# A change to a kernel

A Trainium2 kernel in raw Bass. Each change is traced through the code before it is run; then its result is given, and at the end why.

## The inputs

The reference program's inputs, by name, type and shape:

~~~text
x: float32 [4, 256, 128]
ctx_512: float32 [4, 256, 64]
L0_attn_in_w_cls: float32 [384, 128]
L0_attn_in_b_cls: float32 [384]
L0_attn_out_w_cls: float32 [128, 128]
L0_attn_out_b_cls: float32 [128]
L0_attn_in_w_loc: float32 [384, 128]
L0_attn_in_b_loc: float32 [384]
L0_attn_out_w_loc: float32 [128, 128]
L0_attn_out_b_loc: float32 [128]
L0_xattn_Wk: float32 [128, 128]
L0_xattn_bk: float32 [128]
L0_xattn_Wq: float32 [128, 128]
L0_xattn_bq: float32 [128]
L0_xattn_Wv: float32 [128, 128]
L0_xattn_bv: float32 [128]
L0_xattn_Wck: float32 [64, 128]
L0_xattn_bck: float32 [128]
L0_xattn_Wcq: float32 [128, 128]
L0_xattn_bcq: float32 [128]
L0_xattn_Wcv: float32 [64, 128]
L0_xattn_bcv: float32 [128]
L0_xattn_Wp: float32 [128, 128]
L0_xattn_bp: float32 [128]
L0_ffn_norm_weight: float32 [128]
L0_ffn_router_weight: float32 [16, 128]
L0_ffn_router_bias: float32 [16]
L0_ffn_fc1_weight: float32 [16, 512, 128]
L0_ffn_fc1_bias: float32 [16, 512]
L0_ffn_fc2_weight: float32 [16, 128, 512]
L0_ffn_fc2_bias: float32 [16, 128]
L1_attn_w_ln_z: float32 [128, 128]
L1_attn_b_ln_z: float32 [128]
L1_attn_w_dt: float32 [128, 128]
L1_attn_b_dt: float32 [128]
L1_attn_w_y: float32 [128, 128]
L1_attn_b_y: float32 [128]
L1_attn_w_yact: float32 [128, 128]
L1_attn_b_yact: float32 [128]
L1_attn_h0: float32 [128]
L1_attn_w_fc: float32 [512, 128]
L1_attn_b_fc: float32 [512]
L1_attn_w_fcact: float32 [512, 128]
L1_attn_b_fcact: float32 [512]
L1_attn_w_out: float32 [128, 512]
L1_attn_b_out: float32 [128]
L1_attn_g_sio: float32 [128]
L1_attn_g_ffn: float32 [128]
L1_xattn_Wq: float32 [128, 128]
L1_xattn_bq: float32 [128]
L1_xattn_Wk: float32 [64, 128]
L1_xattn_bk: float32 [128]
L1_xattn_Wv: float32 [64, 128]
L1_xattn_bv: float32 [128]
L1_xattn_Wo: float32 [128, 128]
L1_xattn_bo: float32 [128]
L1_ffn_Wr: float32 [128, 8]
L1_ffn_W1: float32 [8, 128, 192]
L1_ffn_W2: float32 [8, 192, 128]
L1_ffn_W3: float32 [8, 128, 192]
~~~

## The kernel

This version passes the check below. Parts that the changes do not touch are left out, as marked.

~~~python
import concourse.bass as bass
from concourse import mybir
from contextlib import ExitStack
F32 = mybir.dt.float32
BF16 = mybir.dt.bfloat16
U32 = mybir.dt.uint32
ALU = mybir.AluOpType
ACT = mybir.ActivationFunctionType
AX = mybir.AxisListType
BATCH, SEQ, D = 4, 256, 128
CTX_D = 64
HEADS, HD = 16, 8
WIN = 16
P = 128
TILES = BATCH * SEQ // P
TOK = BATCH * SEQ
QT = SEQ // P
E0, F0 = 16, 512
CAP = TOK // E0
PAIRS = E0 // 2
FT = F0 // P
E1, F1 = 8, 192
HT = E1 * F1 // P
# ... lines 24 to 27 left out
LN_EPS, MOE_EPS, RMS_EPS = 1e-5, 1e-5, 1e-6
# ... lines 29 to 55 left out
def memory(nc, ctx):
# ... lines 57 to 61 left out
    def sb(name, shape, dt=F32):
        return ctx.enter_context(nc.sbuf_tensor(name, shape, dt))
    m.sb = sb
# ... lines 65 to 78 left out
    m.arena = sb("arena", [P, 20480])
    a = m.arena
    bf = lambda lo, n: a[:, lo:lo + n].bitcast(BF16)
# ... lines 82 to 86 left out
    m.ident = sb("ident", [P, P])
    m.identb = sb("identb", [P, P], BF16)
# ... lines 89 to 92 left out
    m.eps = sb("eps", [P, 4])
# ... lines 94 to 101 left out
    m.hid = sb("hid", [P, 2, 512])
# ... lines 103 to 106 left out
    m.stats = sb("stats", [P, TILES, 6])
    m.mv = sb("mv", [P, TILES, 2])
    m.rstd = sb("rstd", [P, TILES])
    m.veps = sb("veps", [P, TILES])
# ... lines 111 to 122 left out
def chain(engine, sem):
    count = [0]
    def link(ins):
        count[0] += 1
        ins.then_inc(sem, 1)
        engine.wait_ge(sem, count[0])
    return link
def prelude(nc, m, dram):
    with ExitStack() as ctx:
        m.pre_sems = []
        def sem(n):
            m.pre_sems.append(nc.alloc_semaphore("pre_" + n))
            return m.pre_sems[-1]
        sb = lambda n, s, d=F32: ctx.enter_context(nc.sbuf_tensor("pre_" + n, s, d))
        in_w, in_x, in_c, in_fc, in_res = sem("in_w"), sem("in_x"), sem("in_c"), sem("in_fc"), sem("in_res")
        fc_in = m.fc_loaded
        const, dchain, achain = sem("const"), sem("dchain"), sem("achain")
        s_k, s_ke, s_v, s_ve, s_q, s_qe, s_sc, s_nm, s_ex, s_pn = [sem(n) for n in (
            "k", "ke", "v", "ve", "q", "qe", "sc", "nm", "ex", "pn")]
        s_pt, s_pte, s_cx, s_cxe, s_o = [sem(n) for n in ("pt", "pte", "cx", "cxe", "o")]
        scaled = sem("scaled")
# ... lines 144 to 156 left out
        B = m.bank
# ... lines 158 to 173 left out
        def _(pool):
# ... lines 175 to 181 left out
            def select(t, keep, fill, base, cm, pattern):
                step(g.affine_select(out=t, in_=t, compare_op=keep, fill=fill, base=base,
                                     pattern=pattern, channel_multiplier=cm))
# ... lines 185 to 215 left out
        def _(pe):
# ... lines 217 to 222 left out
            t.matmul(B[4][:, 0:BATCH], w128(m, "cls_q"), m.xT[0][:, 0:TOK:SEQ], start=True, stop=True).then_inc(s_q, 1)
# ... lines 224 to 232 left out
            for i in range(TILES):
                t.transpose(B[7][:, i * HEADS:(i + 1) * HEADS], pc[:, i // 2, (i % 2) * P:(i % 2 + 1) * P],
                            m.ident[0:HEADS, 0:HEADS]).then_inc(s_pt, 1)
# ... lines 236 to 246 left out
        def _(act):
# ... lines 248 to 262 left out
            s.copy(rd[:, :], den[:, :]).then_inc(s_ex, 1)
        @block.vector
        def _(dve):
# ... lines 266 to 269 left out
            v.tensor_tensor(qblk[:, :, :], hmask[:, :].unsqueeze(1).broadcast_to([P, BATCH, HEADS]),
                            q4[:, :].unsqueeze(2).broadcast_to([P, BATCH, HEADS]), ALU.mult).then_inc(s_qe, 1)
            dve.wait_ge(in_c, 32)
            for c in range(2):
                dve.wait_ge(s_v, 4 * c + 4)
                v.tensor_tensor(vc[:, 4 * c:4 * c + 4, :], B[2 + c][:, :].rearrange("p (t e) -> p t e", e=D),
                                row(m, "cls_v").unsqueeze(1).broadcast_to([P, 4, D]), ALU.add).then_inc(s_ve, 1)
# ... lines 277 to 284 left out
            v.tensor_tensor(pc[:, :, :], pc[:, :, :], negm[:, :].unsqueeze(2).broadcast_to([HEADS, BATCH, SEQ]),
                            ALU.mult).then_inc(s_pn, 1)
# ... lines 287 to 291 left out
            v.tensor_reduce(cc[:, :], cx[:, :, :], AX.X, ALU.add).then_inc(s_cxe, 1)
# ... lines 293 to 311 left out
def attention_pipeline(nc, m, jobs, tag, max_banks):
# ... lines 313 to 315 left out
    B = m.bank
# ... lines 317 to 330 left out
    with ExitStack() as ctx:
        sem = lambda n: m.ctx.enter_context(nc.semaphore(tag + n))
        m0_full, m0_read, m1_full, m1_read = sem("m0_full"), sem("m0_read"), sem("m1_full"), sem("m1_read")
        stack = [sem(f"stack{i}") for i in range(3)]
        shift = [sem(f"shift{i}") for i in range(3)]
        high_in, split, v_in = sem("high_in"), sem("split"), sem("v_in")
        max_mm, max_read, scores, exps, pv_done = sem("max_mm"), sem("max_read"), sem("scores"), sem("exps"), sem("pv_done")
        nm_split, nm_rem, nmT_in = sem("nm_split"), sem("nm_rem"), sem("nmT_in")
        ot_in, y_ready, yT_in, x1_ready, x1T_in = sem("ot_in"), sem("y_ready"), sem("yT_in"), sem("x1_ready"), sem("x1T_in")
        dchain, res_ready, var_ready, rstd_ready, veps_ready = sem("dchain"), sem("res_ready"), sem("var_ready"), sem("rstd_ready"), sem("veps_ready")
        cleared, ones_in = sem("cleared"), sem("ones_in")
# ... lines 342 to 355 left out
        def _(sp):
            for n, j in enumerate(jobs):
# ... lines 358 to 366 left out
                parts = m.qkl[n % 2]
                terms = [(0, 0), (0, 1), (0, 2), (1, 0), (1, 1), (2, 0)]
                for part in range(3):
                    if part:
                        sp.wait_ge(split, 3 * n + (1 if part == 1 else 3))
                    for term, (ql, kl) in enumerate(terms):
                        rows = slice(HD * term, HD * term + HD)
                        if ql == part:
                            sp.dma_start(q[rows, :, :], parts[:, part, 0:SEQ]).then_inc(stack[buf], 16)
                        if kl == part:
                            sp.dma_start(k[rows, :, :], parts[:, part, SEQ:2 * SEQ]).then_inc(stack[buf], 16)
# ... lines 378 to 382 left out
        def _(pool):
            g = nc.gpsimd
            g.memset(m.arena[32:64, 6144:12288], 0.0).then_inc(cleared, 1)
            g.memset(m.arena[64:68, 6144:12288], BF16_ONES).then_inc(cleared, 1)
            pool.wait_ge(cleared, 4)
            for slot in range(slots):
                n = at(slot, S_SPLIT)
                if n is not None:
                    j = jobs[n]
                    pool.wait_ge(high_in, n + 1)
                    src, parts = m.qk32[n % 2], m.qkl[n % 2]
                    g.tensor_tensor(parts[:, 1, :], src[:, :], parts[:, 0, :], ALU.subtract).then_inc(split, 1)
                    pool.wait_ge(split, 3 * n + 1)
                    g.tensor_tensor(m.rem[:, :], src[:, :], parts[:, 0, :], ALU.subtract).then_inc(split, 1)
                    pool.wait_ge(split, 3 * n + 2)
                    g.tensor_tensor(parts[:, 2, :], m.rem[:, :], parts[:, 1, :], ALU.subtract).then_inc(split, 1)
                    pool.wait_ge(split, 3 * n + 3)
                    if j.out:
# ... lines 401 to 403 left out
                        g.tensor_tensor(m.xres[:, t, :], j.out["x"][:, t, :],
                                        row(m, j.out["bias"]).unsqueeze(1).broadcast_to([P, QT, D]),
                                        ALU.add).then_inc(res_ready, 1)
                        pool.wait_ge(res_ready, out_no[n] + 1)
                n = at(slot, S_SHIFT - 2)
                if n is not None:
# ... lines 410 to 412 left out
                    x, parts = m.nmax[n % 2], m.nml[n % 2]
                    g.tensor_copy(parts[:, :, 0:HEADS], x[:, :, :]).then_inc(nm_split, 1)
                    pool.wait_ge(nm_split, 2 * n + 1)
                    g.tensor_tensor(parts[:, :, HEADS:2 * HEADS], x[:, :, :], parts[:, :, 0:HEADS],
                                    ALU.subtract).then_inc(nm_split, 1)
                    pool.wait_ge(nm_split, 2 * n + 2)
                n = at(slot, S_OUT + 2)
                if n is not None and jobs[n].out:
                    i = out_no[n]
                    pool.wait_ge(var_ready, i + 1)
                    g.tensor_scalar(m.veps[:, 0:QT], m.mv[:, 0:QT, 1], LN_EPS, None, ALU.add).then_inc(veps_ready, 1)
                    pool.wait_ge(veps_ready, i + 1)
                    g.tensor_tensor(m.rstd[:, 0:QT], m.veps[:, 0:QT], m.eps[:, 0:1].broadcast_to([P, QT]),
                                    ALU.pow).then_inc(rstd_ready, 1)
                    pool.wait_ge(rstd_ready, i + 1)
        @block.tensor
        def _(pe):
            t = nc.tensor
            for slot in range(slots):
# ... lines 432 to 463 left out
                if n is not None:
# ... lines 465 to 468 left out
                    for k in range(QT):
                        lo = j.b * SEQ + k * P
# ... lines 471 to 480 left out
                if n is not None:
# ... lines 482 to 484 left out
                    for q in range(QT):
                        for g in range(2):
                            c = 2 * q + g
                            ins = t.transpose(M0[:, c * P:(c + 1) * P], m.ot[:, g, q * P:(q + 1) * P], m.ident[:, :])
                    ins.then_inc(m0_full, 1)
                n = at(slot, S_YT)
                if n is not None and jobs[n].out:
# ... lines 492 to 494 left out
                    for q in range(QT):
                        ins = t.transpose(M0[:, q * P:(q + 1) * P], m.y[n % 2][:, q, :], m.ident[:, :])
                    ins.then_inc(m0_full, 1)
                n, r = inside(slot, S_MAX)
                if n is not None and r < len(jobs[n].units):
# ... lines 500 to 518 left out
                    if j.kind == CAUSAL:
                        ins = t.matmul(out[:, :, w - P:w], m.identb[:, :], m.causal_qk[:, 0:nh, :],
                                       start=False, stop=True, skip_group_check=True)
                    if j.kind == LOCAL:
                        ins = t.matmul(out, m.identb[:, :], m.local_qk[:, qt, :, :],
# ... lines 524 to 526 left out
                if n is not None:
# ... lines 528 to 535 left out
                    for k, (q0, q1) in enumerate(QSPAN[j.kind]):
# ... lines 537 to 540 left out
                    if j.kind == CAUSAL:
                        ins = t.matmul(bank[:, :].rearrange("p (k c) -> p k c", k=2)[:, :, 0:P], m.identb[:, :],
                                       m.causal_kq[:, :, :], start=False, stop=True, skip_group_check=True)
                    if j.kind == LOCAL:
                        ins = t.matmul(bank[:, 0:o].rearrange("p (k c) -> p k c", k=2), m.identb[:, :],
# ... lines 546 to 548 left out
                if n is not None and r % 4 == 0:
# ... lines 550 to 557 left out
                    for k, (q0, q1) in enumerate(QSPAN[j.kind]):
                        cuts = [q0, q1] if k == 0 or g % 2 or j.kind != LOCAL else [q0, QSPAN[j.kind][0][1], q1]
                        o0 = sum(b - a for a, b in QSPAN[j.kind][:k])
                        for a, b in zip(cuts, cuts[1:]):
                            for i in range(4):
                                h = 4 * g + i
                                lo = (g // 2) * SEQ
                                ins = t.matmul(PV[n % len(PV)][32 * i:32 * i + 32, lo + a:lo + b],
# ... lines 566 to 570 left out
        def _(act):
            s = nc.scalar
            for slot in range(slots):
                n = at(slot, S_QKE)
                if n is not None:
                    j = jobs[n]
                    act.wait_ge(m0_full, m0_no["qk", n] + 1)
                    if n >= 2:
                        act.wait_ge(split, 3 * (n - 1))
# ... lines 580 to 585 left out
                    s.copy(m.qkl[n % 2][:, 0, :], m.qk32[n % 2][:, :]).then_inc(high_in, 1)
                n = at(slot, S_SHIFT + 1)
                if n is not None:
# ... lines 589 to 591 left out
                    s.copy(m.nmT[n % 2][:, :], M1[0:2 * HEADS, 0:P].bitcast(BF16)).then_inc(m1_read, 1)
                    act.wait_ge(m1_read, m1_no["shift", n] + 1)
                    s.sem_inc(nmT_in, 1)
                n = at(slot, S_YT + 1)
                if n is not None and jobs[n].out:
# ... lines 597 to 600 left out
                    s.copy(m.yT[:, :], M0[:, 0:SEQ]).then_inc(m0_read, 1)
                    act.wait_ge(m0_read, m0_no["yt", n] + 1)
                    s.sem_inc(yT_in, 1)
                n = at(slot, S_X1T + 1)
                if n is not None and n in x1ts:
                    act.wait_ge(m0_full, m0_no["x1t", n] + 1)
                    b = jobs[n].b
                    s.copy(jobs[n].out["xT"][:, b * SEQ:(b + 1) * SEQ], M0[:, 0:SEQ]).then_inc(m0_read, 1)
                    act.wait_ge(m0_read, m0_no["x1t", n] + 1)
                    s.sem_inc(x1T_in, 1)
                n = at(slot, S_EV)
                if n is not None:
# ... lines 613 to 615 left out
                    s.copy(m.ot[:, :, :], PV[n % len(PV)][:, :].rearrange("p (g q) -> p g q", g=2)).then_inc(ot_in, 1)
# ... lines 617 to 625 left out
        def _(dve):
            v = nc.vector
            link = chain(dve, dchain)
            v.memset(m.arena[32:64, 0:6144], 0.0).then_inc(cleared, 1)
            v.memset(m.arena[64:66, 0:6144], 0.0).then_inc(cleared, 1)
            link(v.memset(m.arena[:, 16384:20480], 0.0))
# ... lines 632 to 637 left out
            for slot in range(slots):
                n = at(slot, S_VE)
                if n is not None:
# ... lines 641 to 644 left out
                    for k in range(QT):
                        for u in range(2):
                            heads = m.vaug[n % 4][:, k].rearrange("p (g u j) c -> p g u j c", g=2, u=2)
                            split = lambda x: x.rearrange("p (g u j d) -> p g u j d", g=2, u=2, d=HD)[:, :, u]
                            ins = v.tensor_tensor(heads[:, :, u, :, 16 * u:16 * u + HD], split(M1[:, k * D:(k + 1) * D]),
                                                  split(j.vrow), ALU.add)
                    ins.then_inc(m1_read, 1)
                    dve.wait_ge(m1_read, m1_no["v", n] + 1)
                    v.sem_inc(v_in, 1)
                n = at(slot, S_OTT + 1)
                if n is not None:
# ... lines 656 to 663 left out
                    for u in range(2):
                        ins = v.tensor_tensor(yv[:, :, u], ot[:, :, u, :, 0:HD],
                                              rd[:, :, u].unsqueeze(3).broadcast_to([P, 4, 4, HD]), ALU.mult)
                    ins.then_inc(m0_read, 1)
                    dve.wait_ge(m0_read, m0_no["ott", n] + 1)
                    if j.adds:
                        link(v.tensor_tensor(m.y[n % 2][:, :, :], m.y[n % 2][:, :, :], m.y[(n - 1) % 2][:, :, :], ALU.add))
                    v.sem_inc(y_ready, 1)
                n = at(slot, S_OUT + 1)
                if n is not None and jobs[n].out:
# ... lines 674 to 677 left out
                    ts = slice(QT * j.b, QT * j.b + QT)
                    v.tensor_tensor(m.z[:, :, :], M1[:, 0:SEQ].rearrange("p (q d) -> p q d", q=QT),
                                    m.xres[:, ts, :], ALU.add).then_inc(m1_read, 1)
# ... lines 681 to 683 left out
                    for q in range(QT):
                        link(v.bn_stats(m.stats[:, q, :], m.z[:, q, :]))
                    for q in range(QT):
                        ins = v.bn_aggr(m.mv[:, q, :], m.stats[:, q, :])
                    ins.then_inc(var_ready, 1)
                n = at(slot, S_OUT + 3)
                if n is not None and jobs[n].out:
                    j = jobs[n]
                    dve.wait_ge(rstd_ready, out_no[n] + 1)
                    dve.wait_ge(var_ready, out_no[n] + 1)
                    for q in range(QT):
                        ins = v.tensor_scalar(j.out["y"][:, QT * j.b + q, :], m.z[:, q, :], m.mv[:, q, 0:1],
                                              m.rstd[:, q:q + 1], ALU.subtract, ALU.mult)
# ... lines 697 to 735 left out
def expert_choice(nc, m, dram):
    with ExitStack() as ctx:
        sem = lambda n: m.ctx.enter_context(nc.semaphore("moe_" + n))
        sb = lambda n, s, d=F32: ctx.enter_context(nc.sbuf_tensor("moe_" + n, s, d))
        B = m.bank
        a = m.arena
        bf = lambda lo, n: a[:, lo:lo + n].bitcast(BF16)
        onehot = bf(0, 4096).rearrange("p (t s) -> p t s", t=TILES)
        onehotT = bf(4096, 4096).rearrange("p (r t) -> p r t", r=PAIRS)
        fc2 = a[:, 8192:16384].rearrange("p (e f d) -> p e f d", e=E0, f=FT)
        xn = a[:, 16384:17408].rearrange("p (t d) -> p t d", t=TILES)
        xnl = bf(17408, 1536).rearrange("p (l t d) -> p l t d", l=3, t=TILES)
# ... lines 748 to 752 left out
        ones = sb("ones", [E0, TOK], BF16)
        posb = sb("posb", [E0, TOK], BF16)
# ... lines 755 to 760 left out
        pick = sb("pick", [P, TILES, E0])
# ... lines 762 to 770 left out
        wr = sb("wr", [P, E0])
# ... lines 772 to 774 left out
        hid = [m.hid[:, i, :].rearrange("p (a b c) -> p a b c", a=2, c=CAP) for i in range(2)]
        hact = [m.qk32[i][:, :].rearrange("p (a b c) -> p a b c", a=2, c=CAP) for i in range(2)]
        yg = m.xT[1][:, :].rearrange("p (r d) -> p r d", d=D)
        ygl = bf(17408, 1536).rearrange("p (l r d) -> p l r d", l=3, r=PAIRS)
        w_in, fc2_in, const, dchain, achain, pchain = sem("w_in"), sem("fc2_in"), sem("const"), sem("dchain"), sem("achain"), sem("pchain")
        ms_ready, rs_ready, xn_ready, xnT_mm, xnT_in, lg_mm, lg_in = [sem(n) for n in (
            "ms_ready", "rs_ready", "xn_ready", "xnT_mm", "xnT_in", "lg_mm", "lg_in")]
        lgT_mm, lgT_in, pos_ready, posT_mm, posT_in, bc_mm, bc_read = [sem(n) for n in (
            "lgT_mm", "lgT_in", "pos_ready", "posT_mm", "posT_in", "bc_mm", "bc_read")]
        e_ready, xnl_ready, oh_ready, xe_mm, xe_in, gl_ready, gs_mm, gs_in = [sem(n) for n in (
            "e_ready", "xnl_ready", "oh_ready", "xe_mm", "xe_in", "gl_ready", "gs_mm", "gs_in")]
        h_mm, h_in, h_act, y_mm, y_in, ygl_ready, out_mm, fin = [sem(n) for n in (
            "h_mm", "h_in", "h_act", "y_mm", "y_in", "ygl_ready", "out_mm", "fin")]
        var_ready, rstd_ready, ex_in = sem("var_ready"), sem("rstd_ready"), sem("ex_in")
# ... lines 789 to 791 left out
        def _(sp):
            sp.dma_start(wr[:, :], dram["routerT"]).then_inc(w_in, 16)
            sp.dma_start(rb[:, :], dram["router_b"]).then_inc(w_in, 16)
            sp.dma_start(b1[:, :, :], dram["fc1b"]).then_inc(w_in, 16)
            for half in range(2):
                src = dram["fc2b"].rearrange("(r o) d -> o r d", o=2)[half:half + 1, :, :]
                sp.dma_start(b2[64 * half:64 * half + 64, :, :], src.to_broadcast([64, PAIRS, D])).then_inc(w_in, 16)
            sp.dma_start(fc2, dram["fc2T"]).then_inc(fc2_in, 16)
            sp.wait_ge(w_in, 80)
            sp.wait_ge(fc2_in, 16)
        @block.gpsimd
        def _(pool):
            g = nc.gpsimd
            link = chain(pool, pchain)
            link(g.iota(iota_i[:, :], pattern=[[1, CAP]], base=0, channel_multiplier=0))
            link(g.iota(pmod_i[:, :], pattern=[[0, 1]], base=0, channel_multiplier=1))
# ... lines 808 to 810 left out
            link(g.tensor_scalar(pm64[:, :], pmod[:, :], float(CAP), -float(CAP), ALU.is_ge, ALU.mult))
            g.tensor_tensor(pmod[:, :], pmod[:, :], pm64[:, :], ALU.add).then_inc(const, 1)
            pool.wait_ge(const, 2)
            link(g.memset(esel[:, :, :, :], 0.0))
            g.affine_select(out=esel[:, :, :, :], in_=esel[:, :, :, :], compare_op=ALU.not_equal, fill=1.0, base=0,
                            pattern=[[-2, PAIRS], [-1, 2], [0, CAP]], channel_multiplier=1).then_inc(const, 1)
# ... lines 817 to 820 left out
            g.tensor_tensor(m.rstd[:, :], m.veps[:, :], m.eps[:, 0:1].broadcast_to([P, TILES]), ALU.pow).then_inc(rs_ready, 1)
# ... lines 822 to 824 left out
            link(g.tensor_tensor(m.x[1][:, :, :], xn, xnl[:, 0], ALU.subtract))
            link(g.tensor_copy(xnl[:, 1], m.x[1][:, :, :]))
            g.tensor_tensor(xnl[:, 2], m.x[1][:, :, :], xnl[:, 1], ALU.subtract).then_inc(xnl_ready, 1)
            pool.wait_ge(xnl_ready, 1)
            pool.wait_ge(var_ready, 1)
            g.tensor_tensor(m.rstd[:, :], m.veps[:, :], m.eps[:, 0:1].broadcast_to([P, TILES]), ALU.pow).then_inc(rstd_ready, 1)
        @block.tensor
        def _(pe):
            t = nc.tensor
            pe.wait_ge(xn_ready, 1)
            for i in range(TILES):
                t.transpose(B[i // 4][:, (i % 4) * P:(i % 4 + 1) * P], xn[:, i, :], m.ident[:, :]).then_inc(xnT_mm, 1)
            pe.wait_ge(w_in, 80)
            for c in range(2):
                pe.wait_ge(xnT_in, c + 1)
                t.matmul(B[2 + c][0:E0, :], wr[:, :], xnT[:, 512 * c:512 * c + 512], start=True, stop=True).then_inc(lg_mm, 1)
            pe.wait_ge(lg_in, 2)
            for i in range(TILES):
                t.transpose(B[4][:, i * E0:(i + 1) * E0], logits[:, i * P:(i + 1) * P], m.ident[0:E0, 0:E0]).then_inc(lgT_mm, 1)
            pe.wait_ge(pos_ready, 1)
            for i in range(TILES):
                t.transpose(B[5][:, i * E0:(i + 1) * E0], pos[:, i * P:(i + 1) * P], m.ident[0:E0, 0:E0]).then_inc(posT_mm, 1)
# ... lines 847 to 874 left out
            def second(r):
# ... lines 876 to 881 left out
                ins.then_inc(y_mm, 1)
# ... lines 883 to 901 left out
            pe.wait_ge(gs_in, 1)
# ... lines 903 to 910 left out
        def _(act):
            s = nc.scalar
            for c in range(2):
                act.wait_ge(xnT_mm, 4 * c + 4)
                s.copy(xnT[:, 512 * c:512 * c + 512], B[c][:, :]).then_inc(xnT_in, 1)
            act.wait_ge(w_in, 80)
            for c in range(2):
                act.wait_ge(lg_mm, c + 1)
# ... lines 919 to 921 left out
            for c in range(2):
                act.wait_ge(xe_mm, 1)
                s.copy(xeT[:, 512 * c:512 * c + 512], B[c][:, :]).then_inc(xe_in, 1)
            for r in range(PAIRS):
                act.wait_ge(h_in, r + 1)
                if r >= 2:
                    act.wait_ge(y_mm, r - 1)
                s.activation(hact[r % 2][:, :, :, :], hid[r % 2][:, :, :, :], ACT.Gelu).then_inc(h_act, 1)
        @block.vector
        def _(dve):
            v = nc.vector
            link = chain(dve, dchain)
            link(v.tensor_tensor(m.x[1][:, :, :], x2[:, :, :], x2[:, :, :], ALU.mult))
            link(v.tensor_reduce(m.veps[:, :], m.x[1][:, :, :], AX.X, ALU.add))
            v.tensor_scalar(m.veps[:, :], m.veps[:, :], 1.0 / D, MOE_EPS, ALU.mult, ALU.add).then_inc(ms_ready, 1)
            dve.wait_ge(rs_ready, 1)
            link(v.tensor_tensor(xn, x2[:, :, :], m.rstd[:, :].unsqueeze(2).broadcast_to([P, TILES, D]), ALU.mult))
            v.tensor_tensor(xn, xn, row(m, "moe_norm").unsqueeze(1).broadcast_to([P, TILES, D]), ALU.mult).then_inc(xn_ready, 1)
# ... lines 940 to 943 left out
            v.tensor_tensor(lgT[:, :, :], lt, red[:, :].unsqueeze(2).broadcast_to([P, TILES, E0]), ALU.subtract).then_inc(lgT_in, 1)
# ... lines 945 to 950 left out
            link(v.tensor_tensor_scan(pos[:, :], ones[:, :], work[:, :], 0.0, ALU.mult, ALU.add))
            link(v.tensor_tensor(pos[:, :], pos[:, :], work[:, :], ALU.mult))
            v.tensor_scalar(pos[:, :], pos[:, :], -1.0, None, ALU.add).then_inc(pos_ready, 1)
# ... lines 954 to 958 left out
            for i in range(TILES):
                v.tensor_tensor(onehot[:, i, :].rearrange("p (e s) -> p e s", e=E0),
                                iota_s[:, :].unsqueeze(1).broadcast_to([P, E0, CAP]),
                                posT[:, i, :].unsqueeze(2).broadcast_to([P, E0, CAP]), ALU.is_equal).then_inc(oh_ready, 1)
            dve.wait_ge(ex_in, 1)
            link(v.tensor_reduce(red[:, :], gate[:, :, :], AX.X, ALU.add))
            link(v.reciprocal(inv[:, :], red[:, :]))
            link(v.tensor_tensor(gate[:, :, :], gate[:, :, :], inv[:, :].unsqueeze(2).broadcast_to([P, TILES, E0]), ALU.mult))
            link(v.tensor_scalar(pick[:, :, :], posT[:, :, :], 0.0, None, ALU.is_ge))
            link(v.tensor_tensor(gate[:, :, :], gate[:, :, :], pick[:, :, :], ALU.mult))
            link(v.tensor_reduce(red[:, :], gate[:, :, :], AX.X, ALU.add))
            link(v.tensor_scalar(inv[:, :], red[:, :], 0.0, None, ALU.is_equal))
            link(v.tensor_tensor(red[:, :], red[:, :], inv[:, :], ALU.add))
            link(v.reciprocal(inv[:, :], red[:, :]))
            link(v.tensor_tensor(gate[:, :, :], gate[:, :, :], inv[:, :].unsqueeze(2).broadcast_to([P, TILES, E0]), ALU.mult))
            link(v.tensor_copy(gl[:, :, 0, :], gate[:, :, :]))
            link(v.tensor_tensor(grem[:, :, :], gate[:, :, :], gl[:, :, 0, :], ALU.subtract))
            link(v.tensor_copy(gl[:, :, 1, :], grem[:, :, :]))
            v.tensor_tensor(gl[:, :, 2, :], grem[:, :, :], gl[:, :, 1, :], ALU.subtract).then_inc(gl_ready, 1)
            dve.wait_ge(gs_mm, 1)
            for r in range(PAIRS):
                for half in range(2):
                    e = 2 * r + half
                    part = B[6][64 * half:64 * half + 64, r * 3 * E0:(r + 1) * 3 * E0].rearrange("p (l e) -> p l e", l=3)
                    ins = v.tensor_reduce(gslot[64 * half:64 * half + 64, r:r + 1], part[:, :, e], AX.X, ALU.add)
            ins.then_inc(gs_in, 1)
            def bias_in(r):
# ... lines 986 to 988 left out
                v.tensor_tensor(hid[r % 2][:, :, :, :].rearrange("p o f c -> p (o f) c"),
                                B[r % 2][:, :].rearrange("p (g c) -> p g c", c=CAP),
                                b1[:, 2 * r:2 * r + 2, :].rearrange("p o f -> p (o f)").unsqueeze(2).broadcast_to([P, 2 * FT, CAP]),
                                ALU.add).then_inc(h_in, 1)
# ... lines 993 to 1000 left out
            dve.wait_ge(gs_in, 1)
            dve.wait_ge(w_in, 80)
            for c in range(2):
                dve.wait_ge(y_mm, 4 * c + 4)
                part = yg[:, 4 * c:4 * c + 4, :]
                link(v.tensor_tensor(part, B[4 + c][:, :].rearrange("p (r d) -> p r d", d=D), b2[:, 4 * c:4 * c + 4, :], ALU.add))
                link(v.tensor_tensor(part, part, gslot[:, 4 * c:4 * c + 4].unsqueeze(2).broadcast_to([P, 4, D]), ALU.mult))
            rem = m.x[1][:, :, :]
            link(v.tensor_copy(ygl[:, 0], yg[:, :, :]))
            link(v.tensor_tensor(rem, yg[:, :, :], ygl[:, 0], ALU.subtract))
            link(v.tensor_copy(ygl[:, 1], rem))
            v.tensor_tensor(ygl[:, 2], rem, ygl[:, 1], ALU.subtract).then_inc(ygl_ready, 1)
            norm_tiles(nc, m, dve, link, x2, lambda c: B[6 + c][:, :], x3, out_mm,
                       var_ready, rstd_ready)
def norm_tiles(nc, m, dve, link, x, part, y, part_ready, var_ready, rstd_ready):
    v = nc.vector
    for i in range(TILES):
        if i % 4 == 0:
            dve.wait_ge(part_ready, i + 4)
            link(v.tensor_tensor(x[:, i:i + 4, :], x[:, i:i + 4, :],
                                 part(i // 4).rearrange("p (t d) -> p t d", d=D), ALU.add))
        link(v.bn_stats(m.stats[:, i, :], x[:, i, :]))
        link(v.bn_aggr(m.mv[:, i, :], m.stats[:, i, :]))
    v.tensor_scalar(m.veps[:, :], m.mv[:, :, 1], LN_EPS, None, ALU.add).then_inc(var_ready, 1)
    dve.wait_ge(rstd_ready, 1)
    for i in range(TILES):
        link(v.tensor_scalar(y[:, i, :], x[:, i, :], m.mv[:, i, 0:1], m.rstd[:, i:i + 1], ALU.subtract, ALU.mult))
def recurrence(nc, m, dram):
    with ExitStack() as ctx:
        sem = lambda n: m.ctx.enter_context(nc.semaphore("rec_" + n))
        sb = lambda n, s, d=F32: ctx.enter_context(nc.sbuf_tensor("rec_" + n, s, d))
        B = m.bank
        a = m.arena
# ... lines 1034 to 1037 left out
        hid = a[:, 8192:12288].rearrange("p (f t) -> p f t", f=FT)
        sil = [a[:, 12288 + 512 * i:12800 + 512 * i] for i in range(2)]
        ndt = sb("ndt", [P, 1])
        dchain = sem("dchain")
        ms_ready, rs_ready, xn_ready, tr_mm, tr_in = [sem(n) for n in ("ms_ready", "rs_ready", "xn_ready", "tr_mm", "tr_in")]
        p_mm, p_in, neg, gates, h_ready, y_mm, y_in, yt_mm = [sem(n) for n in (
            "p_mm", "p_in", "neg", "gates", "h_ready", "y_mm", "y_in", "yt_mm")]
        ffn_mm, s_in, hid_in, out_mm, var_ready, rstd_ready, zf = [sem(n) for n in (
            "ffn_mm", "s_in", "hid_in", "out_mm", "var_ready", "rstd_ready", "zf")]
        xt_mm = sem("xt_mm")
        xt_in = sem("xt_in")
# ... lines 1049 to 1053 left out
        def _(pool):
            for i in range(2):
                pool.wait_ge(ms_ready, i + 1)
                nc.gpsimd.tensor_tensor(m.rstd[:, :], m.veps[:, :], m.eps[:, 0:1].broadcast_to([P, TILES]), ALU.pow).then_inc(rs_ready, 1)
                pool.wait_ge(rs_ready, i + 1)
            pool.wait_ge(var_ready, 1)
            nc.gpsimd.tensor_tensor(m.rstd[:, :], m.veps[:, :], m.eps[:, 0:1].broadcast_to([P, TILES]), ALU.pow).then_inc(rstd_ready, 1)
        @block.tensor
        def _(pe):
            t = nc.tensor
            def transposed(k):
                pe.wait_ge(xn_ready, k + 1)
                for i in range(TILES):
                    t.transpose(B[i // 4][:, (i % 4) * P:(i % 4 + 1) * P], xn[:, i, :], m.ident[:, :]).then_inc(tr_mm, 1)
# ... lines 1068 to 1070 left out
            for k, name in enumerate(("lnz", "dt", "yact")):
# ... lines 1072 to 1074 left out
            for c in range(2):
                pe.wait_ge(h_ready, 2 * c + 2)
                t.matmul(B[c][:, :], w128(m, "wy"), h[:, 512 * c:512 * c + 512], start=True, stop=True).then_inc(y_mm, 1)
            pe.wait_ge(gates, 1)
            for c in range(2):
                pe.wait_ge(y_in, c + 1)
                for i in range(4 * c, 4 * c + 4):
                    t.transpose(B[2 + i // 4][:, (i % 4) * P:(i % 4 + 1) * P], yT[:, i * P:(i + 1) * P], m.ident[:, :]).then_inc(yt_mm, 1)
            transposed(1)
            pe.wait_ge(tr_in, 4)
            for u in range(2 * FT):
                f, c = divmod(u, 2)
                if u >= 3:
                    pe.wait_ge(hid_in, u - 2)
# ... lines 1089 to 1092 left out
            pe.wait_ge(hid_in, 2 * FT)
            for i in range(TILES):
                for f in range(FT):
                    ins = t.matmul(B[i // 4][:, (i % 4) * D:(i % 4 + 1) * D], hid[:, f, i * P:(i + 1) * P],
# ... lines 1097 to 1099 left out
            for i in range(TILES):
                t.transpose(B[2 + i // 4][:, (i % 4) * P:(i % 4 + 1) * P], m.x[1][:, i, :], m.ident[:, :]).then_inc(xt_mm, 1)
        @block.scalar
        def _(act):
# ... lines 1104 to 1109 left out
            for c in range(2):
                hf = slice(512 * c, 512 * c + 512)
# ... lines 1112 to 1115 left out
            for c in range(2):
                act.wait_ge(p_mm, 5 + c)
                s.activation(sg[:, 512 * c:512 * c + 512], B[6 + c][:, :], ACT.Silu, bias=col(m, "yact")).then_inc(gates, 1)
# ... lines 1119 to 1122 left out
            for u in range(2 * FT):
                f, c = divmod(u, 2)
                act.wait_ge(ffn_mm, u + 1)
                if u >= 2:
                    act.wait_ge(hid_in, u - 1)
                s.activation(sil[u % 2], B[3 + 2 * (u % 3)][:, :], ACT.Silu, bias=col(m, f"act{f}")).then_inc(s_in, 1)
            for c in range(2):
                act.wait_ge(xt_mm, 4 * c + 4)
                s.copy(m.xT[1][:, 512 * c:512 * c + 512], B[2 + c][:, :]).then_inc(xt_in, 1)
        @block.vector
        def _(dve):
            v = nc.vector
            link = chain(dve, dchain)
            def rms(x, k):
                link(v.tensor_tensor(sq, x[:, :, :], x[:, :, :], ALU.mult))
                link(v.tensor_reduce(m.veps[:, :], sq, AX.X, ALU.add))
                v.tensor_scalar(m.veps[:, :], m.veps[:, :], 1.0 / D, RMS_EPS, ALU.mult, ALU.add).then_inc(ms_ready, 1)
                dve.wait_ge(rs_ready, k + 1)
                v.tensor_tensor(xn[:, :, :], x[:, :, :], m.rstd[:, :].unsqueeze(2).broadcast_to([P, TILES, D]), ALU.mult).then_inc(xn_ready, 1)
            rms(x3, 0)
            for c in range(2):
                dve.wait_ge(p_in, c + 1)
                hf = slice(512 * c, 512 * c + 512)
                link(v.tensor_tensor(fg[:, hf], fg[:, hf], zg[:, hf], ALU.mult))
                for b in range(2 * c, 2 * c + 2):
                    sl = slice(b * SEQ, (b + 1) * SEQ)
                    v.tensor_tensor_scan(h[:, sl], og[:, sl], fg[:, sl], col(m, "h0"), ALU.mult, ALU.add).then_inc(h_ready, 1)
            dve.wait_ge(gates, 2)
            for c in range(2):
                hf = slice(512 * c, 512 * c + 512)
                dve.wait_ge(y_mm, c + 1)
                v.scalar_tensor_tensor(out=yT[:, hf], in0=B[c][:, :], scalar=col(m, "wy"), in1=sg[:, hf],
                                       op0=ALU.add, op1=ALU.mult).then_inc(y_in, 1)
            for c in range(2):
                dve.wait_ge(yt_mm, 4 * c + 4)
                link(v.tensor_tensor(xr[:, 4 * c:4 * c + 4, :], B[2 + c][:, :].rearrange("p (t d) -> p t d", d=D),
                                     x3[:, 4 * c:4 * c + 4, :], ALU.add))
            rms(xr, 1)
            link(v.tensor_tensor(xr[:, :, :], xr[:, :, :], x3[:, :, :], ALU.add))
            link(v.tensor_tensor(xr[:, :, :], xr[:, :, :], row(m, "mlp_out").unsqueeze(1).broadcast_to([P, TILES, D]), ALU.add))
            for u in range(2 * FT):
                f, c = divmod(u, 2)
                dve.wait_ge(s_in, u + 1)
                v.scalar_tensor_tensor(out=hid[:, f, 512 * c:512 * c + 512], in0=B[2 + 2 * (u % 3)][:, :],
                                       scalar=col(m, f"fc{f}"), in1=sil[u % 2], op0=ALU.add, op1=ALU.mult).then_inc(hid_in, 1)
            norm_tiles(nc, m, dve, link, xr, lambda c: B[c][:, :], m.x[1], out_mm,
                       var_ready, rstd_ready)
            v.sem_inc(zf, 1)
def top2_mixture(nc, m, out):
    with ExitStack() as ctx:
        sem = lambda n: m.ctx.enter_context(nc.semaphore("top_" + n))
        sb = lambda n, s, d=F32: ctx.enter_context(nc.sbuf_tensor("top_" + n, s, d))
        B = m.bank
        w1, w3 = m.fcw[:, 0:HT * P], m.fcw[:, HT * P:2 * HT * P]
# ... lines 1177 to 1184 stand in the diff
        idxf = sb("idxf", [P, TILES, 2])
        iota_i = sb("iota_i", [P, E1], mybir.dt.int32)
        iota_e = sb("iota_e", [P, E1])
        w = sb("w", [P, TILES, 2])
# ... lines 1189 to 1258 stand in the diff
            link(v.tensor_copy(idxf[:, :, :], idx[:, :, 0:2]))
            v.tensor_tensor(w[:, :, :], top[:, :, 0:2], top[:, :, 0:1].broadcast_to([P, TILES, 2]), ALU.subtract).then_inc(dif, 1)
            dve.wait_ge(ex, 1)
            link(v.tensor_reduce(den[:, :], w[:, :, :], AX.X, ALU.add))
            link(v.reciprocal(den[:, :], den[:, :]))
            link(v.tensor_tensor(w[:, :, :], w[:, :, :], den[:, :].unsqueeze(2).broadcast_to([P, TILES, 2]), ALU.mult))
            dve.wait_ge(iot, 2)
            for k, c in enumerate((comb, comb2)):
                link(v.tensor_tensor(c[:, :, :], iota_e[:, :].unsqueeze(1).broadcast_to([P, TILES, E1]),
# ... lines 1268 to 1295 stand in the diff
        prelude(nc, m, dram)
        nc.clear_and_free_semaphores(m.pre_sems)
        nc.all_engine_barrier()
        layer0_attention(nc, m)
        expert_choice(nc, m, dram)
        recurrence(nc, m, dram)
        layer1_cross(nc, m)
        top2_mixture(nc, m, {"wr": dram["last_r"], "y": out})
def kernel(**inputs):
    import numpy as np
    import concourse.bacc as bacc
    from concourse.bass_utils import run_bass_kernel_spmd as run
    a = {k: np.asarray(v) for k, v in inputs.items()}
    con = np.ascontiguousarray
    def heads_last(w):
        return w.reshape(w.shape[:-1] + (HEADS, HD)).swapaxes(-1, -2).reshape(w.shape)
    def thirds(name):
        return [a[name][i * D:(i + 1) * D] for i in range(3)]
    cw, cb, lw, lb = thirds("L0_attn_in_w_cls"), thirds("L0_attn_in_b_cls"), thirds("L0_attn_in_w_loc"), thirds("L0_attn_in_b_loc")
    mats = {"cls_q": cw[0].T, "cls_k": cw[1].T, "cls_v": cw[2].T, "cls_o": a["L0_attn_out_w_cls"].T,
            "loc_q": heads_last(lw[0].T), "loc_k": heads_last(lw[1].T), "loc_v": lw[2].T, "loc_o": a["L0_attn_out_w_loc"].T,
            "self_q": heads_last(a["L0_xattn_Wq"]), "self_k": heads_last(a["L0_xattn_Wk"]), "self_v": a["L0_xattn_Wv"],
            "cross_q": heads_last(a["L0_xattn_Wcq"]), "self_o": a["L0_xattn_Wp"],
            "lnz": a["L1_attn_w_ln_z"].T, "dt": a["L1_attn_w_dt"].T, "wy": a["L1_attn_w_y"].T, "yact": a["L1_attn_w_yact"].T,
            "enc_q": heads_last(a["L1_xattn_Wq"]), "enc_o": a["L1_xattn_Wo"]}
    mats64 = {"cross_k": heads_last(a["L0_xattn_Wck"]), "cross_v": a["L0_xattn_Wcv"],
              "enc_k": heads_last(a["L1_xattn_Wk"]), "enc_v": a["L1_xattn_Wv"]}
    cols = {"loc_q": heads_last(lb[0]), "loc_k": heads_last(lb[1]), "self_q": heads_last(a["L0_xattn_bq"]),
            "self_k": heads_last(a["L0_xattn_bk"]), "cross_q": heads_last(a["L0_xattn_bcq"]),
            "cross_k": heads_last(a["L0_xattn_bck"]), "enc_q": heads_last(a["L1_xattn_bq"]), "enc_k": heads_last(a["L1_xattn_bk"]),
            "cls_q": cb[0], "cls_k": cb[1], "lnz": a["L1_attn_b_ln_z"], "dt": a["L1_attn_b_dt"], "wy": a["L1_attn_b_y"],
            "yact": a["L1_attn_b_yact"], "h0": a["L1_attn_h0"], "g_sio": a["L1_attn_g_sio"], "g_ffn": a["L1_attn_g_ffn"]}
    for i in range(FT):
        cols[f"fc{i}"] = a["L1_attn_b_fc"][i * P:(i + 1) * P]
        cols[f"act{i}"] = a["L1_attn_b_fcact"][i * P:(i + 1) * P]
    rows = {"loc_v": lb[2], "loc_o": a["L0_attn_out_b_loc"], "cls_v": cb[2], "cls_o": a["L0_attn_out_b_cls"],
            "self_v": a["L0_xattn_bv"], "cross_v": a["L0_xattn_bcv"], "self_o": a["L0_xattn_bp"],
            "moe_norm": a["L0_ffn_norm_weight"], "mlp_out": a["L1_attn_b_out"], "enc_v": a["L1_xattn_bv"], "enc_o": a["L1_xattn_bo"]}
    w1 = a["L1_ffn_W1"].transpose(1, 0, 2).reshape(D, E1 * F1)
    w3 = a["L1_ffn_W3"].transpose(1, 0, 2).reshape(D, E1 * F1)
    w2 = a["L1_ffn_W2"].reshape(HT, P, D).transpose(1, 0, 2).reshape(P, HT * D)
    arrays = {
        "x": a["x"],
        "xT": a["x"].reshape(TOK, D).T,
        "ctxT": a["ctx_512"].reshape(TOK, CTX_D).T,
        "w128": np.stack([mats[n] for n in W128], axis=1),
        "w64": np.stack([mats64[n] for n in W64], axis=1),
        "cols": np.stack([cols[n] for n in COLS], axis=1),
# ... lines 1344 to 1353 left out
        "last": np.concatenate([w1, w3, w2], axis=1),
# ... lines 1355 to 1363 left out
~~~

## The check

Each version is built for the chip and then run in the instruction-level simulator with its race detector on. The run must end, and the outputs must be finite and agree with the reference within bounds. A version can fail by a data race, a semaphore race, a deadlock, NaN or inf, wrong values, a read of memory that it has not written, or a refusal by the build. The simulator fills memory that was never written with NaN and refuses most reads of bytes that still belong to an earlier tile.

## Change 1, to the kernel above

~~~diff
--- before.py
+++ after.py
@@ -1177,8 +1177,14 @@
         w2 = m.fcw[:, 2 * HT * P:3 * HT * P].rearrange("p (f d) -> p f d", d=D)
         wr = sb("wr", [P, E1])
         x5, x5T = m.x[2], m.xT[0]
-        hid = m.arena[:, 0:HT * TOK].rearrange("p (f t) -> p f t", f=HT)
-        sil = [m.arena[:, 12288 + 512 * i:12800 + 512 * i] for i in range(3)]
+        a = m.arena
+        bf = lambda lo, n: a[:, lo:lo + n].bitcast(BF16)
+        hid = [a[:, 512 * i:512 * (i + 1)] for i in range(2)]
+        sil = [a[:, 1024 + 512 * i:1536 + 512 * i] for i in range(2)]
+        outT = a[:, 2048:3072]
+        pick_e = bf(3072, HT * P // 2).rearrange("p (e h) -> p e h", e=E1)
+        pick = bf(3072, HT * P // 2)
+        combT = bf(4096, TOK // 2)
         lg = sb("lg", [P, TILES, E1])
         top = sb("top", [P, TILES, 8])
         idx = sb("idx", [P, TILES, 8], U32)
@@ -1189,70 +1195,121 @@
         den = sb("den", [P, TILES])
         comb = sb("comb", [P, TILES, E1])
         comb2 = sb("comb2", [P, TILES, E1])
-        w_in, iot, dchain, lg_mm, ex, dif, hg_mm, s_in, hid_in, y_mm, y_read = [sem(n) for n in (
-            "w_in", "iot", "dchain", "lg_mm", "ex", "dif", "hg_mm", "s_in", "hid_in", "y_mm", "y_read")]
+        crem = sb("crem", [P, TILES, E1])
+        cpart = sb("cpart", [P, TILES, 3, E1], BF16)
+        w_in, iot, dchain, lg_mm, ex, dif, hg_mm, s_in, gs_in, hid_in = [sem(n) for n in (
+            "w_in", "iot", "dchain", "lg_mm", "ex", "dif", "hg_mm", "s_in", "gs_in", "hid_in")]
+        picks, split, cT_mm, cT_in, cb_mm, o_mm, oT_in, ot_mm = [sem(n) for n in (
+            "picks", "split", "cT_mm", "cT_in", "cb_mm", "o_mm", "oT_in", "ot_mm")]
         var_ready, rstd_ready, stored, done = sem("var_ready"), sem("rstd_ready"), sem("stored"), sem("done")
         block = ctx.enter_context(nc.Block())
+        NU = 2 * HT
+        ACC = (B[6], B[7])
         @block.sync
         def _(sp):
             sp.dma_start(wr[:, :], out["wr"]).then_inc(w_in, 16)
-            sp.wait_ge(done, 1)
-            sp.dma_start(out["y"].rearrange("b (t p) e -> p (b t) e", p=P), m.x[1][:, :, :]).then_inc(stored, 16)
-            sp.wait_ge(stored, 16)
+            y = out["y"].rearrange("b (t p) e -> p (b t) e", p=P)
+            for c in range(2):
+                sp.wait_ge(done, 4 * c + 4)
+                sp.dma_start(y[:, 4 * c:4 * c + 4, :], m.x[1][:, 4 * c:4 * c + 4, :]).then_inc(stored, 16)
+            sp.wait_ge(stored, 32)
         @block.gpsimd
         def _(pool):
             g = nc.gpsimd
             g.iota(iota_i[:, :], pattern=[[1, E1]], base=0, channel_multiplier=0).then_inc(iot, 1)
             pool.wait_ge(iot, 1)
             g.tensor_copy(iota_e[:, :], iota_i[:, :]).then_inc(iot, 1)
-            pool.wait_ge(iot, 2)
-            pool.wait_ge(var_ready, 1)
-            g.tensor_tensor(m.rstd[:, :], m.veps[:, :], m.eps[:, 0:1].broadcast_to([P, TILES]), ALU.pow).then_inc(rstd_ready, 1)
+            g.memset(a[:, 3072:3072 + HT * P // 2], 0.0).then_inc(picks, 1)
+            g.memset(a[:, 4096:4096 + TOK // 2], 0.0).then_inc(picks, 1)
+            for l in range(3):
+                pool.wait_ge(picks, 2 + l)
+                g.affine_select(out=pick_e, in_=pick_e, compare_op=ALU.not_equal, fill=1.0, base=-E1 * l,
+                                pattern=[[-1, E1], [0, F1]], channel_multiplier=1).then_inc(picks, 1)
+            pool.wait_ge(picks, 5)
+            for c in range(2):
+                pool.wait_ge(var_ready, c + 1)
+                g.tensor_tensor(m.rstd[:, 4 * c:4 * c + 4], m.veps[:, 4 * c:4 * c + 4], m.eps[:, 0:1].broadcast_to([P, 4]),
+                                ALU.pow).then_inc(rstd_ready, 1)
+                pool.wait_ge(rstd_ready, c + 1)
         @block.tensor
         def _(pe):
             t = nc.tensor
             keep_warm(nc, m, B[7], 3 * WARM // 2)
             pe.wait_ge(w_in, 16)
             for i in range(TILES):
-                t.matmul(B[7][:, i * E1:(i + 1) * E1], x5T[:, i * P:(i + 1) * P], wr[:, :], start=True, stop=True).then_inc(lg_mm, 1)
+                t.matmul(B[6][:, i * E1:(i + 1) * E1], x5T[:, i * P:(i + 1) * P], wr[:, :], start=True, stop=True).then_inc(lg_mm, 1)
             pe.wait_ge(m.last_loaded, 16)
-            for u in range(2 * HT):
+            def hidden(u):
                 c, f = divmod(u, HT)
-                if u >= 3:
-                    pe.wait_ge(hid_in, u - 2)
-                k = 2 * (u % 3)
+                k = 3 * (u % 2)
+                if u >= 2:
+                    pe.wait_ge(gs_in, u - 1)
                 t.matmul(B[k][:, :], w1[:, f * P:(f + 1) * P], x5T[:, 512 * c:512 * c + 512], start=True, stop=True)
                 t.matmul(B[k + 1][:, :], w3[:, f * P:(f + 1) * P], x5T[:, 512 * c:512 * c + 512],
                          start=True, stop=True).then_inc(hg_mm, 1)
-            pe.wait_ge(hid_in, 2 * HT)
+            def weigh(u):
+                c, f = divmod(u, HT)
+                if u >= 2:
+                    pe.wait_ge(hid_in, u - 1)
+                t.matmul(B[3 * (u % 2) + 2][:, :], pick[:, f * P:(f + 1) * P], combT[:, 512 * c:512 * c + 512],
+                         start=True, stop=True).then_inc(cb_mm, 1)
+            def project(u):
+                c, f = divmod(u, HT)
+                pe.wait_ge(hid_in, u + 1)
+                t.matmul(ACC[c][:, :], w2[:, f, :], hid[u % 2], start=(f == 0), stop=(f == HT - 1)).then_inc(o_mm, 1)
+            def untranspose(c):
+                pe.wait_ge(oT_in, c + 1)
+                for i in range(4):
+                    ins = t.transpose(ACC[c][:, i * P:(i + 1) * P], outT[:, 512 * c + i * P:512 * c + (i + 1) * P], m.ident[:, :])
+                ins.then_inc(ot_mm, 1)
+            hidden(0)
+            hidden(1)
+            pe.wait_ge(split, 1)
             for i in range(TILES):
-                for q in range(2):
-                    u = 2 * i + q
-                    if u >= 6:
-                        pe.wait_ge(y_read, u - 5)
-                    for e in range(q, E1, 2):
-                        lo, dst = e * F1, B[u % 6][:, (e // 2) * D:(e // 2 + 1) * D]
-                        parts = [(lo // P, lo % P, P if lo % P == 0 else 64), (lo // P + 1, 0, 64 if lo % P == 0 else P)]
-                        for k, (f, p0, n) in enumerate(parts):
-                            ins = t.matmul(dst, hid[p0:p0 + n, f, i * P:(i + 1) * P], w2[p0:p0 + n, f, :],
-                                           start=(k == 0), stop=(k == 1))
-                    ins.then_inc(y_mm, 1)
+                ins = t.transpose(B[7][0:3 * E1, i * P // 2:(i + 1) * P // 2].bitcast(BF16),
+                                  cpart[:, i].rearrange("p l e -> p (l e)"), m.identb[:, :])
+            ins.then_inc(cT_mm, 1)
+            pe.wait_ge(picks, 5)
+            pe.wait_ge(cT_in, 1)
+            weigh(0)
+            weigh(1)
+            for u in range(2, NU):
+                hidden(u)
+                weigh(u)
+                project(u - 2)
+                if u == HT + 3:
+                    untranspose(0)
+            project(NU - 2)
+            project(NU - 1)
+            untranspose(1)
         @block.scalar
         def _(act):
             s = nc.scalar
             act.wait_ge(dif, 1)
             s.activation(w[:, :, :], w[:, :, :], ACT.Exp).then_inc(ex, 1)
-            for u in range(2 * HT):
+            def silu(u):
                 act.wait_ge(hg_mm, u + 1)
-                if u >= 3:
-                    act.wait_ge(hid_in, u - 2)
-                s.activation(sil[u % 3], B[2 * (u % 3)][:, :], ACT.Silu).then_inc(s_in, 1)
+                if u >= 2:
+                    act.wait_ge(hid_in, u - 1)
+                s.activation(sil[u % 2], B[3 * (u % 2)][:, :], ACT.Silu).then_inc(s_in, 1)
+            def out_copy(c):
+                act.wait_ge(o_mm, HT * (c + 1))
+                s.copy(outT[:, 512 * c:512 * c + 512], ACC[c][:, :]).then_inc(oT_in, 1)
+            silu(0)
+            silu(1)
+            act.wait_ge(cT_mm, 1)
+            s.copy(combT[0:3 * E1, :], B[7][0:3 * E1, :].bitcast(BF16)).then_inc(cT_in, 1)
+            for u in range(2, NU):
+                silu(u)
+                if u == HT + 2:
+                    out_copy(0)
+            out_copy(1)
         @block.vector
         def _(dve):
             v = nc.vector
             link = chain(dve, dchain)
             dve.wait_ge(lg_mm, 8)
-            link(v.tensor_copy(lg[:, :, :], B[7][:, 0:TILES * E1].rearrange("p (t e) -> p t e", e=E1)))
+            link(v.tensor_copy(lg[:, :, :], B[6][:, 0:TILES * E1].rearrange("p (t e) -> p t e", e=E1)))
             for i in range(TILES):
                 link(v.max(top[:, i, :], lg[:, i, :]))
                 link(v.max_index(idx[:, i, :], top[:, i, :], lg[:, i, :]))
@@ -1268,28 +1325,40 @@
                                      idxf[:, :, k:k + 1].broadcast_to([P, TILES, E1]), ALU.is_equal))
                 link(v.tensor_tensor(c[:, :, :], c[:, :, :], w[:, :, k:k + 1].broadcast_to([P, TILES, E1]), ALU.mult))
             link(v.tensor_tensor(comb[:, :, :], comb[:, :, :], comb2[:, :, :], ALU.add))
-            for u in range(2 * HT):
-                c, f = divmod(u, HT)
+            link(v.tensor_copy(cpart[:, :, 0, :], comb[:, :, :]))
+            link(v.tensor_tensor(crem[:, :, :], comb[:, :, :], cpart[:, :, 0, :], ALU.subtract))
+            link(v.tensor_copy(cpart[:, :, 1, :], crem[:, :, :]))
+            v.tensor_tensor(cpart[:, :, 2, :], crem[:, :, :], cpart[:, :, 1, :], ALU.subtract).then_inc(split, 1)
+            def gated(u):
+                k = 3 * (u % 2)
                 dve.wait_ge(s_in, u + 1)
-                v.tensor_tensor(hid[:, f, 512 * c:512 * c + 512], B[2 * (u % 3) + 1][:, :], sil[u % 3], ALU.mult).then_inc(hid_in, 1)
-            for i in range(TILES):
-                for q in range(2):
-                    u = 2 * i + q
-                    dve.wait_ge(y_mm, u + 1)
-                    for e in range(q, E1, 2):
-                        ins = v.scalar_tensor_tensor(out=x5[:, i, :], in0=B[u % 6][:, (e // 2) * D:(e // 2 + 1) * D],
-                                                     scalar=comb[:, i, e:e + 1], in1=x5[:, i, :], op0=ALU.mult, op1=ALU.add)
-                        if e < E1 - 2:
-                            link(ins)
-                    ins.then_inc(y_read, 1)
-                    dve.wait_ge(y_read, u + 1)
-                link(v.bn_stats(m.stats[:, i, :], x5[:, i, :]))
-                link(v.bn_aggr(m.mv[:, i, :], m.stats[:, i, :]))
-            v.tensor_scalar(m.veps[:, :], m.mv[:, :, 1], LN_EPS, None, ALU.add).then_inc(var_ready, 1)
-            dve.wait_ge(rstd_ready, 1)
-            for i in range(TILES):
-                link(v.tensor_scalar(m.x[1][:, i, :], x5[:, i, :], m.mv[:, i, 0:1], m.rstd[:, i:i + 1], ALU.subtract, ALU.mult))
-            v.sem_inc(done, 1)
+                v.tensor_tensor(sil[u % 2], B[k + 1][:, :], sil[u % 2], ALU.mult).then_inc(gs_in, 1)
+                dve.wait_ge(gs_in, u + 1)
+                dve.wait_ge(cb_mm, u + 1)
+                if u >= 2:
+                    dve.wait_ge(o_mm, u - 1)
+                v.tensor_tensor(hid[u % 2], B[k + 2][:, :], sil[u % 2], ALU.mult).then_inc(hid_in, 1)
+            def norm_half(c):
+                dve.wait_ge(ot_mm, c + 1)
+                ts = slice(4 * c, 4 * c + 4)
+                link(v.tensor_tensor(x5[:, ts, :], x5[:, ts, :], ACC[c][:, :].rearrange("p (t d) -> p t d", d=D), ALU.add))
+                for i in range(4 * c, 4 * c + 4):
+                    link(v.bn_stats(m.stats[:, i, :], x5[:, i, :]))
+                    link(v.bn_aggr(m.mv[:, i, :], m.stats[:, i, :]))
+                v.tensor_scalar(m.veps[:, ts], m.mv[:, ts, 1], LN_EPS, None, ALU.add).then_inc(var_ready, 1)
+            def norm_out(c):
+                dve.wait_ge(rstd_ready, c + 1)
+                for i in range(4 * c, 4 * c + 4):
+                    v.tensor_scalar(m.x[1][:, i, :], x5[:, i, :], m.mv[:, i, 0:1], m.rstd[:, i:i + 1],
+                                    ALU.subtract, ALU.mult).then_inc(done, 1)
+            for u in range(NU):
+                gated(u)
+                if u == HT + 4:
+                    norm_half(0)
+                if u == HT + 6:
+                    norm_out(0)
+            norm_half(1)
+            norm_out(1)
 def build(nc, dram, out):
     with ExitStack() as ctx:
         m = memory(nc, ctx)
~~~

### Trace

1. Hunks in order.
- Views: `hid` is two fp32 pieces at arena 0:1024, `sil` two at 1024:2048, `outT` 2048:3072, `pick` bf16 over 3072:3840, `combT` bf16 over 4096:4608.
- New tensors are `crem` and `cpart`. Semaphores `gs_in`, `picks`, `split`, `cT_mm`, `cT_in`, `cb_mm`, `o_mm`, `oT_in`, `ot_mm` are new; `y_mm` and `y_read` go.
- SP: two stores on `done` 4 and 8. Pool: two memsets, three selects, two half `pow` steps.
- PE: logits go to B[6]; `hidden` uses banks 0,1 / 3,4; `weigh` 2 / 5; `project` B[6] / B[7]; `untranspose` uses the same two; the `cpart` transposes go to B[7].
- ACT: `silu`, the `combT` copy, `out_copy`. DVE: B[6] read, `cpart` split, `gated`, `norm_half`, `norm_out`.

2. Shapes. HT = 8·192/128 = 12 and NU = 24. `pick` needs 1536 bf16 = 768 fp32 columns, so it ends at 3840, below 4096. `combT` needs 1024 bf16 = 512 columns and ends at 4608, far inside 20480. None of the views overlap.

3. Does `pick` select the right rows? The affine value is p - 8l - e, and fill 1.0 lands where it is zero. Rows 8l+e therefore hold 1 over the 192 columns of expert e, for l = 0, 1, 2; other rows stay zero. `cpart` flattened as (l e) gives row 8l+e in the transpose. The product sums three bf16 pieces of the gate, so it is the gate of hidden unit 128f+j. Rows 24..127 of `combT` must be zero, and the memset provides that. The arithmetic is right.

4. Pool chain: the memsets bring `picks` to 2; the selects wait 2, 3, 4 and bring it to 5. Each select waits for the one before it. PE waits `picks` 5 before `weigh(0)`, so every PE read of both regions follows the memsets.

5. Is the other writer of `combT` ordered too? Pool issues `g.memset(a[:, 4096:4096 + TOK // 2], 0.0).then_inc(picks, 1)` over all 128 partitions. ACT issues `s.copy(combT[0:3 * E1, :], B[7][0:3 * E1, :].bitcast(BF16))` over partitions 0..23 of the same columns. ACT's waits before it are `dif` 1, `hg_mm` 1, `hg_mm` 2 and `cT_mm` 1; none is `picks`.

6. Could an indirect edge close it?
- `cT_mm` comes from the PE transposes, and PE has waited by then on `w_in`, `lg_mm`'s operands, `m.last_loaded` and `split` 1. Its `pe.wait_ge(picks, 5)` stands after `ins.then_inc(cT_mm, 1)`.
- `split` comes from DVE, which waited on `lg_mm` 8, `ex` 1 and `iot` 2. `iot` reaches 2 at the `iota_e` copy, which Pool issues before both memsets, so it does not cover them.
- `dif` and `ex` lie on DVE and ACT only.

No path leads from the memset's completion to the copy. In the other direction Pool waits on nothing from ACT before the memset. The two writes overlap in rows 0..23 and are unordered. If the memset came last, the gates would be zeroed; PE's later double wait only ensures both are finished, not which came last. The overview page of the Trainium skill says the engines run in parallel and synchronize only through semaphores, so the likely early timing of the memset gives no order.

7. bf16 transposes into PSUM. Each writes 24 partitions × 128 bf16 = 64 words at word i·64, and i = 7 ends at 512. Input and output are both bf16. The PSUM page of the Trainium skill allows transposes to write the input dtype and places each element properly when pairs are aligned words; 128 unit-step elements meet that. ACT reads 1024 bf16 from B[7] into 1024 of `combT`. This is legal.

8. B[7] and B[6] reuse. `keep_warm` and the transposes are on PE. `project(12)` starts B[7] long after `cT_in` 1. B[6] logits are read by a linked DVE copy before `split`, and PE waits `split` before `project(0)`. Both are closed.

9. Banks of the hidden loop. At u = 2 PE waits `gs_in` 1, meaning that `gated(0)` has read B[1], and through `s_in` 1 that ACT has read B[0]. `weigh(2)` waits `hid_in` 1, so B[2] has been read. At u = 23 the waits are `gs_in` 22 and `hid_in` 22, which cover u = 21 in banks 3, 4, 5. `silu(u)` waits `hid_in` u-1 before reusing `sil`. `gated(u)` waits `o_mm` u-1 before reusing `hid`.

10. Deadlock check. At u = 2 PE needs `gs_in` 1, which needs only `silu(0)`. `gated(0)` then needs `cb_mm` 1, from `weigh(0)`, which needs `cT_in` 1; ACT issues that copy after `silu(1)`, and `hidden(1)` precedes it. At u = 13 `project(11)` makes `o_mm` 12. ACT's `out_copy(0)` stands after `silu(14)`, which needs `hidden(14)`. PE waits for `oT_in` 1 at u = 15, after `hidden(15)` and `project(13)`. DVE needs `ot_mm` 1 only after `gated(16)`, and `hidden(16)` and `weigh(16)` can run first. `o_mm` 24 releases the final `out_copy(1)`. No cycle appears.

11. Norm and store. Pool's `pow` for c = 0 waits `var_ready` 1; DVE's `norm_out(0)` waits `rstd_ready` 1. Half slices 0:4 and 4:8 are disjoint. `done` gets one increment per tile from DVE alone: 4, then 8. The two stores share `stored`, but the only wait is for the total, 32. `outT` halves are separate, and each ACC bank is rewritten by the transposes only after `oT_in`.

12. Weighing. The control flow, banks and arithmetic hold, so values would probably be right in a likely timing. The single fault is the unordered pair of writes to `combT` rows 0..23, Pool memset against ACT copy. It is present on every schedule as a missing order, and a race detector should report it. The remaining doubt is whether the detector counts a pair far apart in simulated time. The forecast is a data race.

Verdict before the run: it fails with a data race (chance of passing: 12 in 100).

### Result

The version failed with a data race.

~~~text
RaceCondition: Single-core race (core 0)
WRITE(arena) without proper synchronization with prior op WRITE(arena) which is Pool instruction #172, but this WRITE is only synchronized with Pool instructions through #170.
Prior Instruction I-7207 :  PL Memset out=[dt.float32@arena_set+4096:[[20480, 128], [1, 512]]] mode=Const constant=0  update:S[top_picks]++1
Current Instruction I-7445 : ACT TensorCopy wait:S[top_cT_mm]>=1 out=[dt.bfloat16@arena_set+8192:[[40960, 24], [1, 1024]]] in=[dt.bfloat16@bank7_set:[[1024, 24], [1, 1024]]]  update:S[top_cT_in]++1
~~~

## Trying a fix

Step 5 found it, and step 6 closed the indirect paths. I-7207 is Pool's second memset, columns 4096 to 4607. I-7445 is the ACT copy into `combT`, bf16 column 8192, 24 partitions, waiting only on `top_cT_mm`. The copy needs a wait for `picks` 2.

~~~diff
--- before.py
+++ after.py
@@ -1299,4 +1299,5 @@
             silu(1)
             act.wait_ge(cT_mm, 1)
+            act.wait_ge(picks, 2)
             s.copy(combT[0:3 * E1, :], B[7][0:3 * E1, :].bitcast(BF16)).then_inc(cT_in, 1)
             for u in range(2, NU):
~~~

Only the two memsets can bring `picks` to 2, because the first select waits for 2, so the copy now follows both. The selects' later increments come after the counted ones and cannot race with this wait. Pool waits for nothing from ACT before the memsets, so no cycle arises. The remaining risk is a second fault hidden behind this stop, in the hidden loop, the output transposes or the half norms; steps 9 to 11 hold on recount. Chance of passing: 88 in 100.

The patched version passed the check.

The run confirms that a direct wait closes the race; the patched version was not run on a chip. The patch cures the fault and keeps the change whole. It gives up only the copy's freedom to run before the clears. The forecast's "steps 9 to 11 hold on recount" is false in one clause: `gs_in` 1 also needs `ex` 1 and `iot` 2, earlier on the DVE queue. By the code, moving `pe.wait_ge(picks, 5)` ahead of the `cpart` transposes would also order the copy after the clears, through `cT_mm` (not run).

## Why change 1 failed

The deciding rule is that engines are ordered only by semaphores. The Trainium skill's architecture overview states it. Before the change each arena view of this stage had one writing engine, DVE for `hid` and ACT for `sil`, and no Pool clear to order.

On a chip a late memset could zero gate rows after the copy, and PE's two waits would not notice. The hazard is real, though Pool's early issue makes it unlikely to show (not run).

The trace in hindsight. The verdict before the run was right, and steps 5 and 6 decided it.

Step 3 is false in "Rows 24..127 of `combT` must be zero": `pick` is zero in those rows, so finite values suffice. The memset supplies them, and the patched version keeps it.

Step 10 is false in "which needs only `silu(0)`": on the DVE queue `gs_in` 1 also stands behind `ex` 1 and `iot` 2. Its finding of no cycle holds.

The doubt in step 12, whether a pair far apart in time is reported, is settled: this pair is. The patched version, which keeps the bank schedule, supports steps 7 to 11 in the simulator, apart from that clause of step 10.

To carry over. When a change clears a whole buffer on one engine and fills part of it from another, check that the filling engine waits, directly or through a chain, for that clear. A wait for both placed only on the later reader does not order the two writes.
